# A change to a kernel

A Trainium2 kernel in Tile for eight cores. Each change is traced through the code before it is run; then its result is given, and at the end why.

## The inputs

From the reference program:

~~~python
kernel_name = 'mk_decoder_postln_d1_seqx_r8_d5aff5'
~~~

The reference program's inputs, by name, type and shape, before any split over the cores:

~~~text
x: bfloat16 [64, 64, 256]
ctx_2048: bfloat16 [64, 64, 256]
mask_1xSxS2_ff0: bfloat16 [1, 64, 64]
L0_attn_qkv: bfloat16 [256, 768]
L0_attn_o_proj: bfloat16 [256, 256]
L0_attn_gamma: bfloat16 [256]
L0_attn_beta: bfloat16 [256]
L0_xattn_Wq: bfloat16 [256, 2048]
L0_xattn_bq: bfloat16 [2048]
L0_xattn_Wk: bfloat16 [256, 512]
L0_xattn_bk: bfloat16 [512]
L0_xattn_Wv: bfloat16 [256, 512]
L0_xattn_bv: bfloat16 [512]
L0_xattn_Wo: bfloat16 [2048, 256]
L0_xattn_qn_w: bfloat16 [128]
L0_xattn_kn_w: bfloat16 [128]
L0_ffn_gate_w: bfloat16 [64, 256]
L0_ffn_gu_w: bfloat16 [64, 128, 256]
L0_ffn_dp_w: bfloat16 [64, 256, 64]
L0_ffn_sh_gate_w: bfloat16 [64, 256]
L0_ffn_sh_up_w: bfloat16 [64, 256]
L0_ffn_sh_down_w: bfloat16 [256, 64]
L0_ffn_sh_gate1_w: bfloat16 [1, 256]
~~~

## The kernel

This version passes the check below.

~~~python
import math
from contextlib import ExitStack
import concourse.bass as bass
from concourse import mybir
from concourse.kernels.custom_comms.mesh import tile_mesh_allgather_device
F32 = mybir.dt.float32
BF = mybir.dt.bfloat16
I32 = mybir.dt.int32
ALU = mybir.AluOpType
AF = mybir.ActivationFunctionType
AX = mybir.AxisListType
GROUPS = [list(range(8))]
SH = ("core_a", "core_b", "hbm")
NT = 4
def input_shard_spec():
    return {
        "x": (SH, None, None),
        "ctx_2048": (SH, None, None),
        "L0_ffn_gu_w": (None, SH, None),
        "L0_ffn_dp_w": (None, SH, None),
    }
def interleave(*gens):
    gens = list(gens)
    while gens:
        for g in list(gens):
            if next(g, "end") == "end":
                gens.remove(g)
def lock(*gens, skew=0):
    live = dict(enumerate(gens))
    step = 0
    while live:
        w = 0
        for t in list(live):
            if step >= t * skew:
                r = next(live[t], "end")
                if r == "end":
                    del live[t]
                else:
                    w += r or 0
        step += 1
        yield w
def chain(*gens):
    for g in gens:
        yield from g
def run(main, *fillers):
    for _ in main:
        for g, n in fillers:
            for _ in range(n):
                next(g, None)
def kernel(tc, ins, outs):
    nc = tc.nc
    out = outs[0]
    V, S, G, T = nc.vector, nc.scalar, nc.gpsimd, nc.tensor
    with ExitStack() as st:
        sb = st.enter_context(tc.sbuf_pool(name="const", bufs=1))
        wk = st.enter_context(tc.sbuf_pool(name="work", bufs=2))
        w4 = st.enter_context(tc.sbuf_pool(name="work4", bufs=4))
        w1 = st.enter_context(tc.sbuf_pool(name="work1", bufs=1))
        wb = st.enter_context(tc.sbuf_pool(name="big", bufs=6))
        wa = st.enter_context(tc.sbuf_pool(name="big2", bufs=2))
        wm = st.enter_context(tc.sbuf_pool(name="mid", bufs=5))
        psT = st.enter_context(tc.psum_pool(name="psT", bufs=1))
        psA = st.enter_context(tc.psum_pool(name="psA", bufs=3))
        psG = st.enter_context(tc.psum_pool(name="psG", bufs=3))
        psO = st.enter_context(tc.psum_pool(name="psO", bufs=1))
        S.preload_act_table_set("natural_log_exp_and_others")
        tpb = psT.tile([128, 2, 512], BF, name="tpb")
        tpn = [0]
        def tp_tile(shape):
            tpn[0] += 1
            n = math.prod(shape[1:])
            ap = tpb[0:shape[0], tpn[0] % 2, 0:n]
            return ap.rearrange("p (a b) -> p a b", a=shape[1]) if len(shape) == 3 else ap
        def load(name, shape, src, eng=None, dt=BF):
            t = sb.tile(shape, dt, name=name)
            (eng or nc.sync).dma_start(out=t[:], in_=src)
            return t
        xf = ins["x"].rearrange("b s h -> (b s) h")
        x_sb = load("x_sb", [128, NT, 256], xf.rearrange("(t p) h -> p t h", p=128))
        rows = sb.tile([6, 128], BF, name="rows")
        S.dma_start(out=rows[0:2, :], in_=ins["L0_attn_gamma"].rearrange("(k p) -> k p", p=128))
        S.dma_start(out=rows[2:4, :], in_=ins["L0_attn_beta"].rearrange("(k p) -> k p", p=128))
        qkv = load("qkv", [128, 2, 768], ins["L0_attn_qkv"].rearrange("(k p) n -> p k n", p=128))
        ctx = load("ctx", [128, NT, 256], ins["ctx_2048"].rearrange("b s h -> (b s) h").rearrange("(t p) h -> p t h", p=128))
        rows2 = sb.tile([4, 128], BF, name="rows2")
        S.dma_start(out=rows2[0:1, :], in_=ins["L0_xattn_qn_w"][:].unsqueeze(0))
        S.dma_start(out=rows2[1:2, :], in_=ins["L0_xattn_kn_w"][:].unsqueeze(0))
        S.dma_start(out=rows2[2:4, :], in_=ins["L0_ffn_sh_gate1_w"].rearrange("o (k p) -> (o k) p", p=128))
        Wk = load("Wk", [128, 2, 512], ins["L0_xattn_Wk"].rearrange("(k p) n -> p k n", p=128))
        brow = sb.tile([128, 3072], BF, name="brow")
        V.memset(brow[:], 0.0)
        G.dma_start(out=brow[0:1, 2048:2560], in_=ins["L0_xattn_bk"][:].unsqueeze(0))
        G.dma_start(out=brow[0:1, 2560:3072], in_=ins["L0_xattn_bv"][:].unsqueeze(0))
        G.dma_start(out=brow[0:1, 0:2048], in_=ins["L0_xattn_bq"][:].unsqueeze(0))
        msk = sb.tile([128, 64], BF, name="msk")
        for i in range(2):
            G.dma_start(out=msk[i * 64:(i + 1) * 64, :], in_=ins["mask_1xSxS2_ff0"][0])
        Wv = load("Wv", [128, 2, 512], ins["L0_xattn_Wv"].rearrange("(k p) n -> p k n", p=128))
        wo1 = load("wo1", [128, 2, 256], ins["L0_attn_o_proj"].rearrange("(k p) n -> p k n", p=128))
        gun = w1.tile([128, 8, 256], BF, name="gun")
        dpn = w1.tile([128, 32, 64], BF, name="dpn")
        gv = ins["L0_ffn_gu_w"].rearrange("e (q j) h -> j e q h", j=2)
        for j in range(2):
            nc.sync.dma_start(out=gun[j * 64:(j + 1) * 64, :, :], in_=gv[j])
        Wq = w1.tile([128, 2, 2048], BF, name="Wq", tag="wqe")
        nc.sync.dma_start(out=Wq[:], in_=ins["L0_xattn_Wq"].rearrange("(k p) n -> p k n", p=128))
        for j in range(2):
            nc.sync.dma_start(out=dpn[j * 64:(j + 1) * 64, :, :], in_=ins["L0_ffn_dp_w"][:, :, :])
        Wo = load("Wo", [128, 16, 256], ins["L0_xattn_Wo"].rearrange("(k p) n -> p k n", p=128))
        gwn = load("gwn", [64, 256], ins["L0_ffn_gate_w"][:, :])
        shn = sb.tile([128, 256], BF, name="shn")
        nc.sync.dma_start(out=shn[0:64, :], in_=ins["L0_ffn_sh_gate_w"][:, :])
        nc.sync.dma_start(out=shn[64:128, :], in_=ins["L0_ffn_sh_up_w"][:, :])
        shd = load("shd", [128, 2, 64], ins["L0_ffn_sh_down_w"].rearrange("(k p) i -> p k i", k=2))
        ident = sb.tile([128, 128], BF, name="ident")
        G.memset(ident[:], 0.0)
        G.affine_select(out=ident[:], in_=ident[:], compare_op=ALU.not_equal, fill=1.0, base=0,
                        pattern=[[-1, 128]], channel_multiplier=1)
        cm = sb.tile([128, 128], F32, name="cm")
        G.memset(cm[:], 0.0)
        G.affine_select(out=cm[:], in_=cm[:], compare_op=ALU.is_ge, fill=-1e30, base=0,
                        pattern=[[-1, 128]], channel_multiplier=1)
        G.affine_select(out=cm[:, 0:64], in_=cm[:, 0:64], compare_op=ALU.is_ge, fill=-1e30, base=63,
                        pattern=[[0, 64]], channel_multiplier=-1)
        ones = sb.tile([128, 1], BF, name="ones")
        V.memset(ones[:], 1.0)
        orow = sb.tile([128, 128], BF, name="orow")
        V.memset(orow[:], 1.0)
        e5 = sb.tile([128, 1], F32, name="e5")
        V.memset(e5[:], 1e-5)
        e6 = sb.tile([128, 1], F32, name="e6")
        V.memset(e6[:], 1e-6)
        mhalf = sb.tile([128, 4], F32, name="mhalf")
        V.memset(mhalf[:], -0.5)
        grp = {"kind": None, "prev": [], "cur": []}
        def act(kind, *a, **kw):
            i = S.activation(*a, **kw).ins
            if kind != grp["kind"]:
                grp["kind"], grp["prev"], grp["cur"] = kind, grp["cur"], []
            grp["cur"].append(i)
            for p in grp["prev"]:
                tc.add_manual_dep(i, p.name, mybir.DependencyInfo(mybir.DependencyClass.NoSync,
                                                                  mybir.DependencyReason.DATA), reason="act table group")
        def rstd_of(dst, var, eps, scale=1.0):
            act("E", dst, var, AF.Ln, bias=eps[:], scale=scale)
            act("E", dst, dst, AF.Exp, scale=-0.5)
        def pow_rstd(x, n, sfx=""):
            rs = w4.tile([128, n], F32, name=f"pw{n}{sfx}")
            G.tensor_tensor(out=rs[:], in0=x, in1=mhalf[:, 0:n], op=ALU.pow)
            return rs
        def ln_stats(y, table=False, sfx=""):
            stt = w4.tile([128, 6], F32, name="bnst" + sfx)
            V.bn_stats(out=stt[:], in_=y)
            mv = w4.tile([128, 2], F32, name="bnmv" + sfx)
            V.bn_aggr(out=mv[:], in_=stt[:])
            if not table:
                V.tensor_scalar(out=mv[:, 1:2], in0=mv[:, 1:2], scalar1=1e-5, scalar2=None, op0=ALU.add)
                return mv, pow_rstd(mv[:, 1:2], 1, sfx)
            rs = w4.tile([128, 1], F32, name="bnrs" + sfx)
            rstd_of(rs[:], mv[:, 1:2], e5)
            return mv, rs
        def ln_apply(eng, dst, y, mv, rs):
            eng.tensor_scalar(out=dst, in0=y, scalar1=mv[:, 0:1], scalar2=rs[:], op0=ALU.subtract, op1=ALU.mult)
        tpp = tp_tile([128, 6])
        T.transpose(tpp[:], rows[:], ident[0:6, 0:6])
        prA = sb.tile([128, 6], F32, name="prA")
        V.tensor_copy(out=prA[:, 0:4], in_=tpp[:, 0:4])
        gam = [prA[:, k:k + 1] for k in range(2)]
        bet = [prA[:, 2 + k:3 + k] for k in range(2)]
        xnT = sb.tile([128, 2, 512], BF, name="xnT")
        x2x = w1.tile([128, NT, 256], BF, name="x2x")
        qk1 = w1.tile([128, 4, 512], BF, name="qk1")
        v1 = sb.tile([128, NT, 256], BF, name="v1")
        def ring(t, kind, shape, dt):
            if t >= 2:
                return psG.tile(shape, dt, name="gu", tag="gu")
            return tp_tile(shape) if kind == "tp" else psA.tile(shape, dt, name=kind, tag=kind)
        def self_pre(t):
            xn = wk.tile([128, 256], BF, name="xn")
            mv, rs = ln_stats(x_sb[:, t, :], t < 2, "f" if t > 1 else "")
            ln_apply(V, xn[:], x_sb[:, t, :], mv, rs)
            G.tensor_tensor(out=x2x[:, t, :], in0=x_sb[:, t, :], in1=x_sb[:, t, :], op=ALU.add)
            yield
            tp = ring(t, "tp", [128, 2, 128], BF)
            for k in range(2):
                T.transpose(tp[:, k, :], xn[:, k * 128:(k + 1) * 128], ident[:])
            for k in range(2):
                V.tensor_scalar(out=xnT[:, k, t * 128:(t + 1) * 128], in0=tp[:, k, :], scalar1=gam[k],
                                scalar2=bet[k], op0=ALU.mult, op1=ALU.add)
            yield
        def self_proj(P):
            cs = slice(P * 256, P * 256 + 256)
            for m in range(2):
                ps = ring(2 * P, "mm", [128, 2, 256], F32)
                for n in range(2):
                    for k in range(2):
                        T.matmul(ps[:, n, :], lhsT=qkv[:, k, (m * 2 + n) * 128:(m * 2 + n + 1) * 128],
                                 rhs=xnT[:, k, cs], start=k == 0, stop=k == 1)
                S.copy(qk1[:, 2 * m:2 * m + 2, cs], ps[:])
            yield
            ps = ring(2 * P, "mm", [128, 2, 256], F32)
            for u in range(2):
                t = P * 2 + u
                for k in range(2):
                    T.matmul(ps[:, u, :], lhsT=xnT[:, k, t * 128:(t + 1) * 128],
                             rhs=qkv[:, k, 512:768], start=k == 0, stop=k == 1)
            S.copy(v1[:, P * 2:P * 2 + 2, :], ps[:])
            yield
        x1f = sb.tile([128, NT, 256], F32, name="x1f")
        x1 = sb.tile([128, NT, 256], BF, name="x1")
        x2 = x1f
        x2T = sb.tile([128, 2, 512], BF, name="x2T")
        WT = sb.tile([128, 512], BF, name="WT")
        sg = sb.tile([128, NT], F32, name="sg")
        def self_tile(t):
            ts = slice(t * 128, (t + 1) * 128)
            sps = ring(t, "mm", [128, 128], F32)
            for k in range(2):
                T.matmul(sps[:], lhsT=qk1[:, k, ts], rhs=qk1[:, 2 + k, ts], start=k == 0, stop=k == 1)
            ssb = wk.tile([128, 128], F32, name="ssb")
            V.scalar_tensor_tensor(out=ssb[:], in0=sps[:], scalar=1.0 / 16, in1=cm[:], op0=ALU.mult, op1=ALU.add)
            mx = w4.tile([128, 1], F32, name="mx1")
            V.tensor_reduce(out=mx[:], in_=ssb[:], axis=AX.X, op=ALU.max, negate=True)
            yield
            p1 = wk.tile([128, 128], BF, name="p1")
            sm = w4.tile([128, 1], F32, name="sm1")
            act("E", p1[:], ssb[:], AF.Exp, bias=mx[:], accum_out=sm[:])
            V.reciprocal(out=sm[:], in_=sm[:])
            tp = ring(t, "tp", [128, 128], BF)
            T.transpose(tp[:], p1[:], ident[:])
            pT = wk.tile([128, 128], BF, name="pT1")
            V.tensor_copy(out=pT[:], in_=tp[:])
            yield
            aps = ring(t, "mm", [128, 2, 128], F32)
            for k in range(2):
                T.matmul(aps[:, k, :], lhsT=v1[:, t, k * 128:(k + 1) * 128], rhs=pT[:], start=True, stop=True)
            aT = wk.tile([128, 2, 128], BF, name="aT1")
            S.copy(aT[:], aps[:])
            yield
            ops = ring(t, "mm", [128, 256], F32)
            for k in range(2):
                T.matmul(ops[:], lhsT=aT[:, k, :], rhs=wo1[:, k, :], start=k == 0, stop=k == 1)
            y = wk.tile([128, 256], F32, name="yf")
            V.scalar_tensor_tensor(out=y[:], in0=ops[:], scalar=sm[:], in1=x2x[:, t, :], op0=ALU.mult, op1=ALU.add)
            mv, rs = ln_stats(y[:], t < 2, "f" if t > 1 else "")
            ln_apply(V, x1[:, t, :], y[:], mv, rs)
            ln_apply(V, x1f[:, t, :], y[:], mv, rs)
            yield
        tpp = tp_tile([128, 4])
        T.transpose(tpp[:], rows2[:], ident[0:4, 0:4])
        prB = sb.tile([128, 4], F32, name="prB")
        V.tensor_copy(out=prB[:], in_=tpp[:])
        wqk = sb.tile([128, 1], F32, name="wqk")
        V.tensor_tensor(out=wqk[:], in0=prB[:, 0:1], in1=prB[:, 1:2], op=ALU.mult)
        guT = sb.tile([128, 8, 2048], BF, name="guT")
        dpT = sb.tile([128, 8, 1024], BF, name="dpT")
        def expert_weights():
            gul = w1.tile([128, 2, 8, 128], BF, name="gul")
            for k in range(2):
                for h in range(2):
                    tp = psO.tile([128, 4, 128], BF, name="mo", tag="mo")
                    for q in range(4):
                        T.transpose(tp[:, q, :], gun[:, h * 4 + q, k * 128:(k + 1) * 128], ident[:])
                    S.copy(gul[:, k, h * 4:h * 4 + 4], tp[:])
                    yield
            tile_mesh_allgather_device(tc, guT[:], gul[:].rearrange("p k q e -> p (k q e)"), "R p f -> S p R f",
                                       replica_groups=GROUPS)
            dpl = w1.tile([128, 32, 32], BF, name="dpl")
            for j in range(2):
                js = slice(j * 64, (j + 1) * 64)
                G.tensor_copy(out=dpl[js], in_=dpn[js].rearrange("p h (q j) -> p j q h", j=2)[:, j])
            tile_mesh_allgather_device(tc, dpT[:], dpl[:].rearrange("p q h -> p (q h)"), "R p f -> S p R f",
                                       replica_groups=GROUPS)
            yield
        guv = guT[:].rearrange("p r (k q e) -> p r k q e", k=2, q=8)
        dpv = dpT[:].rearrange("p r (q h) -> p q r h", q=32)
        ctxT = sb.tile([128, 2, 512], BF, name="ctxT")
        kT = sb.tile([128, 4, 512], BF, name="kT")
        v2 = sb.tile([128, NT, 512], BF, name="v2")
        def kv_tile(t):
            ts = slice(t * 128, (t + 1) * 128)
            tp = psG.tile([128, 2, 128], BF, name="gu", tag="gu")
            for k in range(2):
                T.transpose(tp[:, k, :], ctx[:, t, k * 128:(k + 1) * 128], ident[:])
            V.tensor_copy(out=ctxT[:, :, ts], in_=tp[:])
            yield
            ps = psG.tile([128, 4, 128], F32, name="gu", tag="gu")
            psf = ps[:].rearrange("p k d -> p (k d)")
            T.matmul(psf, lhsT=orow[:], rhs=brow[:, 2048:2560], start=True, stop=False)
            for k in range(2):
                T.matmul(psf, lhsT=ctxT[:, k, ts], rhs=Wk[:, k, :], start=False, stop=k == 1)
            ksq = wk.tile([128, 4, 128], BF, name="ksq")
            S.activation(ksq[:], ps[:], AF.Square)
            kss = w4.tile([128, 4], F32, name="kss")
            V.tensor_reduce(out=kss[:], in_=ksq[:], axis=AX.X, op=ALU.add)
            V.tensor_scalar(out=kss[:], in0=kss[:], scalar1=128e-6, scalar2=None, op0=ALU.add)
            kss = pow_rstd(kss[:], 4)
            kn = wk.tile([128, 4, 128], BF, name="kn")
            V.tensor_tensor(out=kn[:], in0=ps[:], in1=kss[:].unsqueeze(2).to_broadcast([128, 4, 128]), op=ALU.mult)
            yield
            tp = psG.tile([128, 4, 128], BF, name="gu", tag="gu")
            for k in range(4):
                T.transpose(tp[:, k, :], kn[:, k, :], ident[:])
            S.activation(kT[:, :, ts], tp[:], AF.Copy, scale=wqk[:])
            ps = psG.tile([128, 512], F32, name="gu", tag="gu")
            T.matmul(ps[:], lhsT=orow[:], rhs=brow[:, 2560:3072], start=True, stop=False)
            for k in range(2):
                T.matmul(ps[:], lhsT=ctxT[:, k, ts], rhs=Wv[:, k, :], start=False, stop=k == 1)
            S.copy(v2[:, t, :], ps[:])
            yield
        gwT = sb.tile([128, 2, 65], BF, name="gwT")
        shT = sb.tile([128, 2, 128], BF, name="shT")
        sdT = sb.tile([64, 2, 128], BF, name="sdT")
        def small_weights():
            tp = psO.tile([128, 2, 64], BF, name="mo", tag="mo")
            for k in range(2):
                T.transpose(tp[:, k, :], gwn[:, k * 128:(k + 1) * 128], ident[0:64, 0:64])
            V.tensor_copy(out=gwT[:, :, 0:64], in_=tp[:])
            V.tensor_copy(out=gwT[:, :, 64], in_=prB[:, 2:4])
            tp = psO.tile([128, 2, 128], BF, name="mo", tag="mo")
            for k in range(2):
                T.transpose(tp[:, k, :], shn[:, k * 128:(k + 1) * 128], ident[:])
            V.tensor_copy(out=shT[:], in_=tp[:])
            sps = psO.tile([64, 2, 128], BF, name="mo", tag="mo")
            for k in range(2):
                T.transpose(sps[:, k, :], shd[:, k, :], ident[:])
            V.tensor_copy(out=sdT[:], in_=sps[:])
            yield
        def cross_tile(t):
            def early(shape):
                return (psA if t < 2 else psG).tile(shape, F32, name="mm", tag="mm" if t < 2 else "gu")
            tp = tp_tile([128, 2, 128]) if t < 2 else psA.tile([128, 2, 128], BF, name="mm", tag="mm")
            for k in range(2):
                T.transpose(tp[:, k, :], x1[:, t, k * 128:(k + 1) * 128], ident[:])
            x1T = wk.tile([128, 2, 128], BF, name="x1T")
            V.tensor_copy(out=x1T[:], in_=tp[:])
            yield 0.5
            qT = wb.tile([128, 2, 16, 64], BF, name="qT", tag="b")
            sq = wb.tile([128, 2, 16, 64], BF, name="sq", tag="b")
            for g in range(4):
                ps = early([128, 4, 128])
                for h in range(4):
                    hh = slice((g * 4 + h) * 128, (g * 4 + h + 1) * 128)
                    T.matmul(ps[:, h, :], lhsT=brow[:, hh], rhs=orow[:], start=True, stop=False)
                    for k in range(2):
                        T.matmul(ps[:, h, :], lhsT=Wq[:, k, hh], rhs=x1T[:, k, :], start=False, stop=k == 1)
                qs = qT[:, :, g * 4:(g + 1) * 4, :]
                S.copy(qs.rearrange("p b h s -> p h b s"), ps[:].rearrange("p h (b s) -> p h b s", b=2))
                (V if g else G).tensor_tensor(out=sq[:, :, g * 4:(g + 1) * 4, :], in0=qs, in1=qs, op=ALU.mult)
                if g % 2:
                    yield 1.0
            ss = early([128, 8, 2])
            for j in range(8):
                for b in range(2):
                    T.matmul(ss[:, j, b:b + 1], lhsT=sq[:, b, 2 * j:2 * j + 2, :].rearrange("p h s -> p (h s)"),
                             rhs=ones[:], start=True, stop=True)
            rq = w4.tile([128, 16], F32, name="rq")
            rstd_of(rq[:], ss[:].rearrange("p j b -> p (j b)"), e6, 1.0 / 128)
            yield 1.0
            s2 = wb.tile([128, 16, 64], F32, name="s2", tag="b")
            for hf in range(2):
                ps = early([128, 8, 64])
                for jj in range(4):
                    j = hf * 4 + jj
                    for b in range(2):
                        T.matmul(ps[:, jj * 2 + b, :],
                                 lhsT=qT[:, b, 2 * j:2 * j + 2, :].rearrange("p h s -> p (h s)"),
                                 rhs=kT[:, j // 2, t * 128 + b * 64:t * 128 + b * 64 + 64], start=True, stop=True)
                h8 = slice(hf * 8, hf * 8 + 8)
                V.tensor_tensor(out=s2[:, h8, :], in0=ps[:],
                                in1=rq[:, h8].unsqueeze(2).to_broadcast([128, 8, 64]), op=ALU.mult)
                G.tensor_tensor(out=s2[:, h8, :], in0=s2[:, h8, :],
                                in1=msk[:].unsqueeze(1).to_broadcast([128, 8, 64]), op=ALU.add)
                yield 1.0
            mx = w4.tile([128, 16], F32, name="mx2")
            p = wm.tile([128, 16, 64], BF, name="p2", tag="m")
            sm = w4.tile([128, 16], F32, name="sm2")
            pT = wm.tile([128, 8, 128], BF, name="pT2", tag="m")
            for hf in range(2):
                h8 = slice(hf * 8, hf * 8 + 8)
                V.tensor_reduce(out=mx[:, h8], in_=s2[:, h8, :], axis=AX.X, op=ALU.max, negate=hf == 1)
                if hf == 0:
                    V.tensor_tensor(out=s2[:, h8, :], in0=s2[:, h8, :],
                                    in1=mx[:, h8].unsqueeze(2).to_broadcast([128, 8, 64]), op=ALU.subtract)
                yield 1.5
            act("E", p[:, 0:8, :], s2[:, 0:8, :], AF.Exp)
            for i in range(8, 16):
                act("E", p[:, i, :], s2[:, i, :], AF.Exp, bias=mx[:, i:i + 1])
            yield 0.0
            for hf in range(2):
                h8 = slice(hf * 8, hf * 8 + 8)
                V.tensor_reduce(out=sm[:, h8], in_=p[:, h8, :], axis=AX.X, op=ALU.add)
                V.reciprocal(out=sm[:, h8], in_=sm[:, h8])
                G.tensor_tensor(out=p[:, h8, :], in0=p[:, h8, :],
                                in1=sm[:, h8].unsqueeze(2).to_broadcast([128, 8, 64]), op=ALU.mult)
            yield 1.5
            for hf in range(2):
                tp = tp_tile([128, 4, 128])
                for jj in range(4):
                    j = hf * 4 + jj
                    T.transpose(tp[:, jj, :], p[:, 2 * j:2 * j + 2, :].rearrange("p b e -> p (b e)"), ident[:])
                S.copy(pT[:, hf * 4:hf * 4 + 4, :], tp[:])
            yield 1.0
            aT = wa.tile([128, 16, 128], BF, name="aT2", tag="a")
            for kp in range(2):
                pss = [psA.tile([128, 2, 256], F32, name="mm", tag="mm") for b in range(2)]
                for kk in range(2):
                    kv = kp * 2 + kk
                    for b in range(2):
                        T.matmul(pss[b][:, kk, :], lhsT=v2[b * 64:b * 64 + 64, t, kv * 128:(kv + 1) * 128],
                                 rhs=pT[b * 64:b * 64 + 64, 2 * kv:2 * kv + 2, :].rearrange("p j c -> p (j c)"),
                                 start=True, stop=True)
                for b in range(2):
                    o = aT[:, kp * 8:kp * 8 + 8, b * 64:b * 64 + 64]
                    i = pss[b][:].rearrange("p k (h s) -> p (k h) s", s=64)
                    S.copy(o, i)
            yield 1.0
            ops = psA.tile([128, 256], F32, name="mm", tag="mm")
            for h in range(16):
                T.matmul(ops[:], lhsT=aT[:, h, :], rhs=Wo[:, h, :], start=h == 0, stop=h == 15)
            y = wk.tile([128, 256], F32, name="y")
            V.tensor_tensor(out=y[:], in0=ops[:], in1=x1f[:, t, :], op=ALU.add)
            mv, rs = ln_stats(y[:])
            x2b = wk.tile([128, 256], BF, name="x2b")
            ln_apply(V, x2b[:], y[:], mv, rs)
            ln_apply(V, x2[:, t, :], y[:], mv, rs)
            yield 1.5
            ts = slice(t * 128, (t + 1) * 128)
            tp = tp_tile([128, 2, 128])
            for k in range(2):
                T.transpose(tp[:, k, :], x2b[:, k * 128:(k + 1) * 128], ident[:])
            V.tensor_copy(out=x2T[:, :, ts], in_=tp[:])
            lps = psA.tile([128, 65], F32, name="mm", tag="mm")
            for k in range(2):
                T.matmul(lps[:], lhsT=x2T[:, k, ts], rhs=gwT[:, k, :], start=k == 0, stop=k == 1)
            lg = wk.tile([128, 65], F32, name="lg")
            V.tensor_copy(out=lg[:], in_=lps[:])
            yield 0.5
            m8 = w4.tile([128, 8], F32, name="m8")
            V.max(out=m8[:], in_=lg[:, 0:64])
            zap = wk.tile([128, 64], F32, name="zap")
            V.match_replace(out=zap[:], in_to_replace=m8[:], in_values=lg[:, 0:64], imm_value=-1e30)
            V.tensor_tensor(out=zap[:], in0=zap[:], in1=lg[:, 0:64], op=ALU.not_equal)
            nm = w4.tile([128, 1], F32, name="nm")
            de = wk.tile([128, 64], F32, name="de")
            sgt = sg[:, t:t + 1]
            if t < 2:
                V.tensor_scalar(out=nm[:], in0=m8[:, 0:1], scalar1=-1.0, scalar2=None, op0=ALU.mult)
                act("E", de[:], lg[:, 0:64], AF.Exp, bias=nm[:])
                V.tensor_scalar(out=sgt, in0=lg[:, 64:65], scalar1=-80.0, scalar2=None, op0=ALU.max)
                act("E", sgt, sgt, AF.Exp, scale=-1.0)
                V.tensor_scalar(out=sgt, in0=sgt, scalar1=1.0, scalar2=None, op0=ALU.add)
                V.reciprocal(out=sgt, in_=sgt)
            else:
                V.tensor_scalar(out=nm[:], in0=m8[:, 0:1], scalar1=-0.5, scalar2=None, op0=ALU.mult)
                th = wk.tile([128, 65], F32, name="ee")
                act("S", th[:, 0:64], lg[:, 0:64], AF.Tanh, bias=nm[:], scale=0.5)
                act("S", th[:, 64:65], lg[:, 64:65], AF.Tanh, scale=0.5)
                V.tensor_scalar(out=sgt, in0=th[:, 64:65], scalar1=0.5, scalar2=0.5, op0=ALU.mult, op1=ALU.add)
                V.tensor_scalar(out=de[:], in0=th[:, 0:64], scalar1=-1.0, scalar2=1.0, op0=ALU.mult, op1=ALU.add)
                V.reciprocal(out=de[:], in_=de[:])
                V.scalar_tensor_tensor(out=de[:], in0=th[:, 0:64], scalar=1.0, in1=de[:], op0=ALU.add, op1=ALU.mult)
            V.tensor_tensor(out=de[:], in0=de[:], in1=zap[:], op=ALU.mult)
            s8 = w4.tile([128, 1], F32, name="s8")
            V.tensor_reduce(out=s8[:], in_=de[:], axis=AX.X, op=ALU.add)
            V.reciprocal(out=s8[:], in_=s8[:])
            w = wk.tile([128, 2, 64], BF, name="w")
            V.tensor_scalar(out=w[:], in0=de[:].unsqueeze(1).to_broadcast([128, 2, 64]), scalar1=s8[:],
                            scalar2=None, op0=ALU.mult)
            yield 1.0
            tp = tp_tile([128, 128])
            T.transpose(tp[:], w[:].rearrange("p j e -> p (j e)"), ident[:])
            V.tensor_copy(out=WT[:, ts], in_=tp[:])
            yield 0.5
        outv = out.rearrange("b s h -> (b s) h").rearrange("(r t p) h -> p r t h", r=8, t=NT)
        def moe(t0, nt):
            hs = slice(t0 * 128, (t0 + nt) * 128)
            N = nt * 128
            nq = 2 // nt
            st = {}
            def gu_tile(n, shape=(128, 2, 256)):
                if t0 and n % 5 > 1:
                    return psA.tile(list(shape), F32, name="gu", tag="mm")
                return psG.tile(list(shape), F32, name="gu", tag="gu")
            def shared():
                gus = gu_tile(0, (64, 2, N))
                for g in range(2):
                    for k in range(2):
                        T.matmul(gus[:, g, :], lhsT=shT[:, k, g * 64:(g + 1) * 64], rhs=x2T[:, k, hs],
                                 start=k == 0, stop=k == 1)
                ssl = wk.tile([64, N], BF, name="ssl")
                act("S", ssl[:], gus[:, 0, :], AF.Silu)
                sit = wk.tile([64, N], BF, name="sit")
                V.tensor_tensor(out=sit[:], in0=gus[:, 1, :], in1=ssl[:], op=ALU.mult)
                st["ysh"] = ysh = w1.tile([128, nt, 256], F32, name=f"ysh{t0}")
                ps = gu_tile(1, (128, nt, 256))
                for u in range(nt):
                    T.matmul(ps[:, u, :], lhsT=sit[:, u * 128:(u + 1) * 128], rhs=sdT[:].rearrange("p k h -> p (k h)"),
                             start=True, stop=True)
                for u in range(nt):
                    V.scalar_tensor_tensor(out=ysh[:, u, :], in0=ps[:, u, :], scalar=sg[:, t0 + u:t0 + u + 1],
                                           in1=x2[:, t0 + u, :], op0=ALU.mult, op1=ALU.add)
                yield
            def experts():
                st["ops"] = ops = psO.tile([128, nt, 8, 32], F32, name="mo", tag="mo")
                for n in range(32 // nq):
                    gu = gu_tile(n, (128, 2, nq, N))
                    for j in range(nq):
                        q = n * nq + j
                        for g in range(2):
                            for k in range(2):
                                T.matmul(gu[:, g, j, :], lhsT=guv[:, g * 4 + q // 8, k, q % 8, :], rhs=x2T[:, k, hs],
                                         start=k == 0, stop=k == 1)
                    sl = w4.tile([128, nq, N], BF, name="sl")
                    act("S", sl[:], gu[:, 0], AF.Silu)
                    sw = w4.tile([128, nq, N], BF, name="sw")
                    (V if t0 or n % 4 == 3 else G).tensor_tensor(out=sw[:], in0=sl[:], op=ALU.mult,
                                                            in1=WT[:, hs].unsqueeze(1).to_broadcast([128, nq, N]))
                    it = w4.tile([128, nq, N], BF, name="it")
                    V.tensor_tensor(out=it[:], in0=gu[:, 1], in1=sw[:], op=ALU.mult)
                    for j in range(nq):
                        q = n * nq + j
                        for u in range(nt):
                            T.matmul(ops[:, u], lhsT=it[:, j, u * 128:(u + 1) * 128], rhs=dpv[:, q],
                                     start=q == 0 and u == 0, stop=q == 31, skip_group_check=True)
                    yield
            def end():
                ops, ysh = st["ops"], st["ysh"]
                ob = w1.tile([128, nt, 256], BF, name=f"ob{t0}")
                for u in range(nt):
                    y = wk.tile([128, 256], F32, name="y")
                    V.tensor_tensor(out=y[:], in0=ops[:, u].rearrange("p r h -> p (r h)"), in1=ysh[:, u, :], op=ALU.add)
                    mv, rs = ln_stats(y[:])
                    ln_apply(V, ob[:, u, :], y[:], mv, rs)
                for u in range(nt):
                    every = (wa if t0 < 2 else wb).tile([128, 8, 256], BF, name="every", tag="a" if t0 < 2 else "b")
                    tile_mesh_allgather_device(tc, every[:], ob[:, u, :], "R p f -> S p R f", replica_groups=GROUPS)
                    nc.sync.dma_start(out=outv[:, :, t0 + u, :], in_=every[:])
                yield
            return shared(), experts(), end()
        pairs = [(0, 1), (2, 3)]
        def front(P):
            a, b = pairs[P]
            yield from lock(self_pre(a), self_pre(b))
            yield from self_proj(P)
            yield from lock(self_tile(a), self_tile(b))
        def kvs(P):
            a, b = pairs[P]
            yield from lock(kv_tile(a), kv_tile(b))
        def trace(g, n=None):
            while n is None or n > 0:
                if next(g, "end") == "end":
                    return
                n = n - 1 if n else n
        run(front(0), (front(1), 1))
        fill = chain(kvs(0), kvs(1), expert_weights(), small_weights())
        c0 = lock(cross_tile(0), cross_tile(1), skew=1)
        c1 = lock(cross_tile(2), cross_tile(3), skew=1)
        for _ in range(6):
            next(c0)
            trace(fill, 3)
        trace(fill)
        shA, moA, endA = moe(0, 2)
        shB, moB, endB = moe(2, 1)
        shC, moC, endC = moe(3, 1)
        m0 = chain(shA, moA)
        run(c0, (c1, 1))
        for _ in c1:
            trace(m0, 3)
        trace(m0)
        trace(shB)
        trace(moB, 2)
        trace(endA)
        trace(moB)
        trace(shC)
        trace(moC, 2)
        trace(endB)
        trace(moC)
        trace(endC)
~~~

## The check

Each version is built for the chip and then run in the instruction-level simulator with its race detector on. The run must end, and the outputs must be finite and agree with the reference within bounds. A version can fail by a data race, a semaphore race, a deadlock, NaN or inf, wrong values, a read of memory that it has not written, or a refusal by the build. The simulator fills memory that was never written with NaN and refuses most reads of bytes that still belong to an earlier tile. Tile gives a tile its slot at its first write; tiles of one tag take their slots in the order in which the code first writes them, while other ready work may be reordered; a deadlock over slots is found when the kernel is built.

## Change 1, to the kernel above

~~~diff
--- before.py
+++ after.py
@@ -553,18 +553,18 @@
                     return
                 n = n - 1 if n else n
         run(front(0), (front(1), 1))
-        fill = chain(kvs(0), kvs(1), expert_weights(), small_weights())
+        fill = chain(kvs(0), kvs(1))
         c0 = lock(cross_tile(0), cross_tile(1), skew=1)
         c1 = lock(cross_tile(2), cross_tile(3), skew=1)
         for _ in range(6):
             next(c0)
-            trace(fill, 3)
-        trace(fill)
+            trace(fill, 1)
+        late = chain(expert_weights(), small_weights())
         shA, moA, endA = moe(0, 2)
         shB, moB, endB = moe(2, 1)
         shC, moC, endC = moe(3, 1)
         m0 = chain(shA, moA)
-        run(c0, (c1, 1))
+        run(c0, (c1, 1), (late, 1))
         for _ in c1:
             trace(m0, 3)
         trace(m0)
~~~

### Trace

1. The diff has one hunk, in the driver code at the end.
- `fill` loses `expert_weights()` and `small_weights()`. It then holds only `kvs(0)` and `kvs(1)`, which write `ctxT`, `kT` and `v2` and use PSUM tag `gu`.
- `trace(fill, 3)` becomes `trace(fill, 1)`, and the closing `trace(fill)` goes.
- `late = chain(expert_weights(), small_weights())` is new. It writes `gul`, `guT`, `dpl`, `dpT`, `gwT`, `shT`, `sdT` and uses PSUM tag `mo`.
- `run(c0, (c1, 1))` gains `(late, 1)`, one step of `late` per step of `c0`.

2. Steps in `kvs(P)`. `kv_tile` has three yields: stage 0 writes `ctxT[:, :, ts]`, stage 1 writes `kn`, and stage 2 writes `kT[:, :, ts]` and `v2[:, t, :]`. In `lock` with skew 0, steps 0 to 2 run these stages for both tiles. On step 3 both generators return "end" and are deleted, and the `yield w` after the inner loop still fires. One `kvs` therefore gives 4 yields, and `fill` gives 8.

3. Trips of `trace(fill, 1)`. With `n` at 1, one `next` runs, `n` becomes 0 and the loop stops. The `for _ in range(6)` loop therefore gives six steps in all:
- trips 1 to 3 run stages 0, 1 and 2 of tiles 0 and 1;
- trip 4 is the empty step;
- trip 5 runs stage 0 of tiles 2 and 3;
- trip 6 runs stage 1 of tiles 2 and 3.

Stage 2 of tiles 2 and 3 would be the seventh step. Before the change, up to 18 steps plus `trace(fill)` covered it.

4. Does anything else advance `fill`? Later lines use `m0`, `late`, `c0`, `c1`, and the `sh`, `mo` and `end` generators. `fill` is named nowhere after the loop, so the generator stays suspended after stage 1.

5. Are the pair-0 reads of `kT` still after their writes? `cross_tile(0)` yields after `x1T` (step 0), twice in the `g` loop (steps 1 and 2), and after `rq` (step 3). Its first score matmul is in step 4, the fifth `next(c0)`, which follows trip 4 of `fill`. Stage 2 of tiles 0 and 1 was traced at trip 3. `cross_tile(1)` is one step later still. This pair is sound.

6. Do the pair-1 reads have a writer? `cross_tile(2)` step 4 uses `rhs=kT[:, j // 2, t * 128 + b * 64:t * 128 + b * 64 + 64]`, so for `t` = 2 the columns begin at 256 and end at 383; `t` = 3 takes 384 to 511. The only writer of `kT` is `S.activation(kT[:, :, ts], tp[:], AF.Copy, scale=wqk[:])`, traced for columns 0 to 255 only. `v2[:, 2, :]` and `v2[:, 3, :]` likewise lack their `S.copy(v2[:, t, :], ps[:])`. Both tiles are in the `const` pool with one slot under their own names, so no other tile supplies these bytes. The matmul reads bytes that were never written, on any schedule, on all eight cores.

7. Does `c1` reach that step? A skewed pair of 16-yield generators gives 18 yields. Six of `c0`'s are used, so `run` has 12 trips, and `c1` takes its step 4 on the fifth. The read is issued.

8. Does `late` finish before its readers? `expert_weights` has 4 + 1 yields and `small_weights` has one, 6 in all, within the 12 trips. On trip i (from 0), `c0` takes step 6 + i and `late` follows. `gwT` is written on trip 5. Its first read, the `lps` matmul in step 13 of `cross_tile(0)`, comes on trip 7. `guT`, `dpT`, `shT` and `sdT` are first read by `m0`, started after `run`. The order holds.

9. Could tag `mo`, with one buffer, block? Its tiles are first written as four of `gul`, three of `small_weights`, then `ops` of `experts`. Each of the first seven is drained by a copy traced beside it, needing nothing later. No cycle appears. The suspended `fill` holds `kn` tiles that no traced instruction reads, and nothing waits for a stage-2 reader.

10. Weighing. No fault shows in the moved weight work. The shortened `fill` leaves half of `kT` and `v2` unwritten, and the score matmul of tile 2 meets this first, on every schedule. The bytes are NaN-filled, so NaN would also spread into `s2`. The source is a read of never-written memory, and that is the expected failure.

Verdict before the run: it reads memory that it has not written, or goes out of bounds (chance of passing: 2 in 100).

### Result

The version read memory that it had not written, or went out of bounds.

~~~text
concourse.bass_interp.WorkerFailure: Worker process crashed during simulation: 1 (exit code 1), 2 (exit code 1), 3 (exit code 1), 4 (exit code 1), 5 (exit code 1), 6 (exit code 1), 7 (exit code 1), 8 (exit code 1)
Worker 1 raised RuntimeError: Attempt to read data for sbuf tensor kT_216 (id: 45) accessed memory that's uninitialized
(The other workers' errors are in this exception's `raised`, and on stderr.)
~~~

## Trying a fix

Steps 3, 4 and 6 found it: the message's `kT_216` is the `kT` whose columns 256 to 511 lack their `S.activation`. The repair must finish `fill` before `c1` starts. Putting `fill` inside `late` would push `gwT` behind its first read, so it is drained after the loop.

~~~diff
--- before.py
+++ after.py
@@ -560,4 +560,5 @@
             next(c0)
             trace(fill, 1)
+        trace(fill)
         late = chain(expert_weights(), small_weights())
         shA, moA, endA = moe(0, 2)
~~~

The drain traces stage 2 of tiles 2 and 3, filling the rest of `kT` and `v2` before `run` starts `c1`. `late` keeps its six steps, so `gwT` still precedes the `lps` matmul. Those tiles take four `gu` tiles over three buffers, each drained by a copy beside it, before `c1` uses the tag. A fault in the moved gathers, hidden by the early crash, remains a small risk. Chance of passing: 91 in 100.

The patched version passed the check.

The pass confirms that every `kT` and `v2` column that `c1` reads is now written, and clears the order of the moved weight work in the simulator; nothing was run on a chip. This is a cure, and `late` stays inside `run`. The cause's "must finish `fill` before `c1` starts" is too strong: the first such read comes on the fifth trip of `run`. By the count, `trace(fill, 2)` in the loop would also mend it, since its up to 12 calls cover the 8 yields of `fill`; that was not run.

## Why change 1 failed

The deciding rule is that a suspended generator emits nothing more; it comes from the code. Before the change, `trace(fill, 3)` in the loop covered all 14 yields of the longer chain ahead of `c1`. A chip would be harmed by the failing version: no instruction fills the missing bytes, so the second pair of tiles would attend to leftover SBUF contents (not run).

The trace in hindsight. Step 3 decided it by counting six of the seven steps needed; steps 4 and 6 closed it by finding no other advance of `fill` and no other writer. The recounts agree: 8 yields for `fill`, 16 for `cross_tile`, 18 for the skewed pair, 12 trips of `run`, `late` done by trip 5 and `gwT` first read on trip 7. The aside in step 10, that NaN would also spread into `s2`, was not seen, because the run stopped at the read.

The patched version keeps `late` at one step per trip and the single `mo` buffer, so the pass bears out the order of step 8 and the slots of step 9 for the check. No second fault showed.

To carry over. When a change thins how often a filler generator is advanced or drops its closing drain, count its yields, including the empty one after a `lock`, and check that every stage runs before the first reader of what it writes.
